# A change to a kernel

A Trainium2 kernel in raw Bass. Each change is traced through the code before it is run; then its result is given, and at the end why.

## The inputs

The reference program's inputs, by name, type and shape:

~~~text
L0_attn_x: float32 [4, 1024, 128]
L0_attn_w_qkv: float32 [384, 128]
L0_attn_b_qkv: float32 [384]
L0_attn_w_lepe: float32 [128, 1, 3]
L0_attn_b_lepe: float32 [128]
L0_ffn_g_shared: float32 [128]
L0_ffn_W1_s: float32 [2, 128, 512]
L0_ffn_b1_s: float32 [2, 512]
L0_ffn_W2_s: float32 [2, 512, 128]
L0_ffn_b2_s: float32 [2, 128]
L0_ffn_g_routed: float32 [128]
L0_ffn_W1_r: float32 [8, 128, 512]
L0_ffn_b1_r: float32 [8, 512]
L0_ffn_W2_r: float32 [8, 512, 128]
L0_ffn_b2_r: float32 [8, 128]
L0_ffn_centroids: float32 [128, 8]
~~~

## The kernel

This version passes the check below. Parts that the changes do not touch are left out, as marked.

~~~python
import concourse.bass as bass
from concourse import mybir
from contextlib import ExitStack
P = 128
C = 128
B, T = 4, 1024
NTOK = B * T
TILES = NTOK // P
BT = T // P
H, D = 16, 8
HG, J = 4, 4
GF = J * D
HID = 512
HT = HID // P
ES, ER = 2, 8
E = ES + ER
TOPK = 2
ROUTED = TOPK * NTOK // 512 + ER - 1
CH = 512
NCH = NTOK // CH
CT = CH // P
B1_AT, B2_AT = HID, HID + HT
W2_ROW = HID + HT + C
SCALE = float(D) ** -0.5
LN_EPS = 1e-5
RMS_EPS = 1.1920929e-07
F32 = mybir.dt.float32
F32R = mybir.dt.float32r
ALU = mybir.AluOpType
ACT = mybir.ActivationFunctionType
AX = mybir.AxisListType
def wait_apart(eng, sem, value, passed):
    eng.wait_ge(sem, value)
    eng.sem_inc(passed, 1)
class Chain:
    def __init__(self, eng, sem, base=0, passed=None):
        self.eng, self.sem, self.base, self.n, self.passed = eng, sem, base, 0, passed
    def did(self, ins):
        ins.then_inc(self.sem, 1)
        self.n += 1
        return ins
    def settle(self, apart=False):
        self.eng.wait_ge(self.sem, self.base + self.n)
        if apart:
            self.eng.sem_inc(self.passed, 1)
def prologue(nc, keep, ffn, io, psum):
    QT = BT
    STEPS = 6
    ZERO = ROUTED * C
    with ExitStack() as ctx:
        def sb(name, shape, dt=F32):
            return ctx.enter_context(nc.sbuf_tensor(name, shape, dt))
        def sem(name):
            return ctx.enter_context(nc.semaphore(name))
# ... lines 55 to 103 left out
        def _(sp):
            x_v = io["x"].rearrange("b (t p) c -> b p t c", p=P)
            for b in range(B):
                sp.dma_start(x_q[:, b, :, :], x_v[b, :, :, :]).then_inc(x_in[b], 16)
                if b == 0:
                    sp.dma_start(ident[:, :], io["ident"]).then_inc(const_in, 16)
                    sp.dma_start(gains[:, :], io["gains"]).then_inc(const_in, 16)
                    sp.dma_start(cent[:, :], io["cent"]).then_inc(const_in, 16)
                    sp.dma_start(ffn["rank"][:, :, :], io["rank"]).then_inc(const_in, 16)
            sp.dma_start(w1_in[:, :, :], io["w1"][:, 0:ES, :]).then_inc(w1_ld, 16)
            for k in ("before", "ones", "steps", "places"):
                sp.dma_start(ffn[k][:, :], io[k]).then_inc(count_in, 16)
            sp.dma_start(ffn["w2s"][:, :, :], io["w2"][:, 0:ES, :]).then_inc(ffn_in, 16)
            for k in ("wv", "cols", "gain_r"):
                sp.dma_start(ffn[k][:, :], io[k]).then_inc(ffn_in, 16)
            sp.wait_ge(zero_ok, 1)
            rows = ZERO // C
            blank = io["slots"].rearrange("(g p r) c -> g p (r c)", p=P, r=rows)
            for g in range(ROUTED * CH // (P * rows)):
                sp.dma_start(blank[g, :, :], zero[:, :]).then_inc(zero_st, 16)
            sp.wait_ge(zero_st, 16 * (ROUTED * CH // (P * rows)))
            sp.wait_ge(ffn_in, 64)
            sp.wait_ge(count_in, 64)
        @block.gpsimd
        def _(pool):
            nc.gpsimd.memset(zero[:, :], 0.0).then_inc(zero_ok, 1)
        @block.vector
        def _(dve):
            def batch(b):
                own_steps = Chain(dve, own, b * STEPS, passed)
                xb = x_q[:, b, :, :]
                dve.wait_ge(x_in[b], 16)
                for t in range(QT):
                    last = nc.vector.bn_stats(st[:, t, :], xb[:, t, :])
                own_steps.did(last)
                if b > 0:
                    low_parts(b - 1)
                own_steps.settle(apart=True)
                for t in range(QT):
                    last = nc.vector.bn_aggr(mv[:, t, :], st[:, t, :])
                own_steps.did(last)
                own_steps.settle()
                nc.vector.tensor_scalar(var_eps[:, :], mv[:, :, 1], LN_EPS, None, ALU.add).then_inc(var_ok, 1)
                dve.wait_ge(var_ok, b + 1)
                own_steps.did(nc.vector.reciprocal(rvar[:, :], var_eps[:, :]))
                own_steps.settle()
                own_steps.did(nc.vector.tensor_tensor(ms[:, :], mv[:, :, 1], rvar[:, :], ALU.mult))
                own_steps.settle()
                nc.vector.tensor_scalar(ms_eps[:, :], ms[:, :], RMS_EPS, None, ALU.add).then_inc(ms_ok, 1)
                dve.wait_ge(sd_ok, b + 1)
                own_steps.did(nc.vector.reciprocal(rstd[:, :], sd[:, :]))
                dve.wait_ge(rms_ok, b + 1)
                if b > 0:
                    dve.wait_ge(xr_ok, QT * b)
                own_steps.did(nc.vector.reciprocal(rrms[:, :], rms[:, :]))
                own_steps.settle()
                dve.sem_inc(rrms_ok, 1)
                for t in range(QT):
                    nc.vector.tensor_scalar(acc[:, b * QT + t, :], xb[:, t, :], mv[:, t, 0:1], rstd[:, t:t + 1],
                                            ALU.subtract, ALU.mult).then_inc(xn_ok, 1)
                assert own_steps.n == STEPS
            def low_parts(b):
                for h in range(2):
                    cols = slice(b * T + h * CH, b * T + (h + 1) * CH)
                    dve.wait_ge(xr_hi, 2 * b + h + 1)
                    nc.vector.scalar_tensor_tensor(ffn["xrl"][:, cols], tr_r[h][:, :], gains[:, 0:1],
                                                   ffn["xrh"][:, cols].bitcast(F32),
                                                   ALU.mult, ALU.subtract).then_inc(xrT_out, 1)
            dve.wait_ge(const_in, 16 * 4)
            for b in range(B):
                batch(b)
            for e in range(ES):
                dve.wait_ge(w1_hi, e + 1)
                nc.vector.tensor_tensor(ffn["w1l"][:, e, :], w1_in[:, e, :], ffn["w1h"][:, e, :].bitcast(F32),
                                        ALU.subtract).then_inc(w1_lo, 1)
            low_parts(B - 1)
        @block.scalar
        def _(act):
            act.wait_ge(const_in, 16 * 4)
            for b in range(B):
                act.wait_ge(var_ok, b + 1)
                nc.scalar.activation(sd[:, :], var_eps[:, :], ACT.Sqrt).then_inc(sd_ok, 1)
                act.wait_ge(ms_ok, b + 1)
                nc.scalar.activation(rms[:, :], ms_eps[:, :], ACT.Sqrt).then_inc(rms_ok, 1)
                act.wait_ge(rrms_ok, b + 1)
                for t in range(QT):
                    act.wait_ge(xn_ok, QT * b + t + 1)
                    nc.scalar.activation(xr_all[:, b * QT + t, :], acc[:, b * QT + t, :], ACT.Copy,
                                         scale=rrms[:, t:t + 1]).then_inc(xr_ok, 1)
                for h in range(2):
                    act.wait_ge(xnT_full, 2 * b + h + 1)
                    nc.scalar.activation(xnT[:, b * T + h * CH:b * T + (h + 1) * CH], tr_n[h][:, :],
                                         ACT.Copy).then_inc(xnT_out, 1)
                for h in range(2):
                    act.wait_ge(xrT_full, 2 * b + h + 1)
                    nc.scalar.activation(ffn["xrh"][:, b * T + h * CH:b * T + (h + 1) * CH], tr_r[h][:, :],
                                         ACT.Copy, scale=gains[:, 0:1]).then_inc(xr_hi, 1)
                if b == 1:
                    act.wait_ge(w1_ld, 16)
                    for e in range(ES):
                        nc.scalar.activation(ffn["w1h"][:, e, :], w1_in[:, e, :], ACT.Copy).then_inc(w1_hi, 1)
            act.wait_ge(logit_ok, 1)
            nc.scalar.activation(ffn["th"][:, :, :], logit[:, 0:TILES * ER].rearrange("p (t e) -> p t e", e=ER),
                                 ACT.Tanh, scale=0.5).then_inc(th_ok, 1)
            act.wait_ge(th_ok, 1)
        @block.tensor
        def _(pe):
            pe.wait_ge(const_in, 16 * 4)
            for b in range(B):
                for h in range(2):
                    pe.wait_ge(xn_ok, QT * b + 4 * (h + 1))
                    if b > 0:
                        pe.wait_ge(xnT_out, 2 * (b - 1) + h + 1)
                    for k in range(4):
                        last = nc.tensor.transpose(tr_n[h][:, k * P:(k + 1) * P], acc[:, b * QT + 4 * h + k, :],
                                                   ident[:, :])
                    last.then_inc(xnT_full, 1)
                for h in range(2):
                    pe.wait_ge(xr_ok, QT * b + 4 * (h + 1))
                    if b > 0:
                        pe.wait_ge(xrT_out, 2 * (b - 1) + h + 1)
                    for k in range(4):
                        last = nc.tensor.transpose(tr_r[h][:, k * P:(k + 1) * P], xr_all[:, b * QT + 4 * h + k, :],
                                                   ident[:, :])
                    last.then_inc(xrT_full, 1)
                pe.wait_ge(xnT_out, 2 * b + 2)
                for t in range(b * BT, (b + 1) * BT):
                    last = nc.tensor.matmul(logit[:, t * ER:(t + 1) * ER], xnT[:, t * P:(t + 1) * P], cent[:, :],
                                            start=True, stop=True)
            last.then_inc(logit_ok, 1)
def experts(nc, keep, ffn, io, psum):
    SHARED = NCH
    UNITS = SHARED + ROUTED
    LAG = 2
    HB = 4
    COUNT_AT, CONV_AT, TURN_AT = 4, 0, 5
    CONV_IN = {2: 0, 3: 1, 5: 2, 7: 3}
    SPARE, DEEP = 2, 3
    with ExitStack() as ctx:
        def sb(name, shape, dt=F32):
            return ctx.enter_context(nc.sbuf_tensor(name, shape, dt))
        def sem(name):
            return ctx.enter_context(nc.semaphore(name))
# ... lines 247 to 260 left out
        hit = sb("hit", [P, TILES, ER])
        pick = [sb(f"pick{i}", [P, TILES, ER]) for i in range(TOPK)]
        both = sb("both", [P, TILES, ER])
        part = sb("part", [P, TILES, ER])
        best = sb("best", [P, TILES])
        total = sb("total", [P, TILES])
        rtotal = sb("rtotal", [P, TILES])
        of_tile = sb("of_tile", [P, ER, TILES])
        running = sb("running", [P, ER, TILES])
        upto = sb("upto", [P, ER])
        count = sb("count", [P, ER])
        over = sb("over", [P, ER, BT])
        blocks = sb("blocks", [P, ER])
        blocks_upto = sb("blocks_upto", [P, ER])
        moved = sb("moved", [P, ER])
        past = sb("past", [P, ROUTED, ER])
        which = sb("which", [P, ROUTED])
        slot = sb("slot", [P, TILES, ER])
        slot_f = [sb(f"slot_f{i}", [P, TILES]) for i in range(TOPK)]
        nil = sb("nil", [P, TILES * ER])
        hid_ps = psum[0:HB]
        y_ps = psum[4:6]
        aux = [psum[6], psum[7]]
        passed = sem("f_passed")
        route = sem("f_route")
        both_ok = sem("f_both_ok")
        rank_full = sem("f_rank_full")
        listed = sem("f_listed")
        placed = sem("f_placed")
        ready = sem("f_ready")
        moved_in = sem("f_moved_in")
        x_in = [sem(f"f_x_in{i}") for i in range(DEEP)]
        w1_in = [sem(f"f_w1_in{i}") for i in range(DEEP)]
        w2_in = [sem(f"f_w2_in{i}") for i in range(DEEP)]
        aux_full = sem("f_aux_full")
        x_hi_ok = sem("f_x_hi_ok")
        x_lo_ok = sem("f_x_lo_ok")
        w_hi_ok = sem("f_w_hi_ok")
        w_lo_ok = sem("f_w_lo_ok")
        hid_full = sem("f_hid_full")
        gelu_ok = sem("f_gelu_ok")
        down_ok = sem("f_down_ok")
        y_out = sem("f_y_out")
        y_st = [sem(f"f_y_st{i}") for i in range(SPARE)]
        v_full = sem("f_v_full")
        v_ok = sem("f_v_ok")
        conv_own = sem("f_conv_own")
        conv_ok = sem("f_conv_ok")
        turn_full = sem("f_turn_full")
        turn_ok = sem("f_turn_ok")
        ident, xnT, acc, lep = keep["ident"], keep["xnT"], keep["acc"], keep["lep"]
        wv, cols = ffn["wv"], ffn["cols"]
        block = ctx.enter_context(nc.Block())
        def of(u):
            return ES * HT if u < SHARED else HT
        def hids_before(u):
            return ES * HT * min(u, SHARED) + HT * max(0, u - SHARED)
        def steps():
            return [(u, q) for u in range(UNITS) for q in range(of(u))]
        def next_at(u, q):
            return SHARED - 1 <= u < UNITS - 1 and q == (of(u) - 1 if u < SHARED else of(u) - 3)
        def batch_at(u, q, at):
            return CONV_IN.get(u) if q == at else None
        @block.sync
        def _(sp):
            x_v = io["slots"].rearrange("(k t p) c -> k p t c", p=P, t=CT)
            y_v = io["answers"].rearrange("(k t p) c -> k p t c", p=P, t=CT)
            e_now = [None] * DEEP
            def load_first(k):
                i = k % DEEP
                e_now[i] = sp.value_load(keep["expert"][0:1, k:k + 1], min_val=0, max_val=ER - 1)
                if k >= DEEP:
                    sp.wait_ge(x_lo_ok, k - DEEP + 1)
                    sp.wait_ge(w_lo_ok, k - DEEP + 1)
                sp.dma_start(w_raw[i][:, :], io["w1"][:, bass.ds(e_now[i] + ES, 1), :].rearrange("p a n -> p (a n)"))\
                  .then_inc(w1_in[i], 16)
                if k == 0:
                    sp.wait_ge(moved_in, 16 * TOPK * TILES)
                sp.dma_start(x_tok[i][:, :, :], x_v[k, :, :, :]).then_inc(x_in[i], 16)
            def load_second(k):
                i = k % DEEP
                if k >= DEEP:
                    sp.wait_ge(down_ok, hids_before(SHARED + k - DEEP + 1))
                    sp.wait_ge(y_out, SHARED + k - DEEP + 1)
                sp.dma_start(w_2[i][:, :], io["w2"][:, bass.ds(e_now[i] + ES, 1), :].rearrange("p a n -> p (a n)"))\
                  .then_inc(w2_in[i], 16)
            def store(k):
                sp.wait_ge(y_out, SHARED + k + 1)
                sp.dma_start(y_v[k, :, :, :], y_tok[k % SPARE][:, :, :]).then_inc(y_st[k % SPARE], 16)
            sp.wait_ge(listed, 1)
            for k in range(ROUTED + DEEP):
                if k < ROUTED:
                    load_first(k)
                if 1 <= k <= ROUTED:
                    load_second(k - 1)
                if k >= DEEP:
                    store(k - DEEP)
            for i in range(SPARE):
                sp.wait_ge(y_st[i], 16 * ((ROUTED + SPARE - 1 - i) // SPARE))
        @block.gpsimd
        def _(pool):
            pool.wait_ge(placed, 1)
            for t in range(TILES):
                for k in range(TOPK):
                    nc.gpsimd.indirect_dma_start(out=io["slots"], out_offset=bass.IndirectOffsetOnAxis(
                        ap=keep["slot"][:, k, t:t + 1], axis=0), in_=ffn["xr_all"][:, t, :], in_offset=None)\
                      .then_inc(moved_in, 16)
            pool.wait_ge(moved_in, 16 * TOPK * TILES)
        @block.tensor
        def _(pe):
            pe.sem_inc(passed, 1)
            def prepare(k):
                pe.wait_ge(x_in[k % DEEP], 16 * (k // DEEP + 1))
                if k == 0:
                    pe.wait_ge(turn_ok, 2 * B)
                elif k == 1:
                    pe.wait_ge(turn_ok, 2 * B)
                if k >= 2:
                    pe.wait_ge(x_lo_ok, k - 1)
                for t in range(CT):
                    last = nc.tensor.transpose(aux[k % 2][:, t * P:(t + 1) * P], x_tok[k % DEEP][:, t, :],
                                               ident[:, :])
                last.then_inc(aux_full, 1)
            def up(u, q):
                n = hids_before(u) + q
                bank = hid_ps[n % HB]
                if n >= HB:
                    pe.wait_ge(gelu_ok, n - HB + 1)
                if u < SHARED:
                    e, m = q // HT, slice(q % HT * P, (q % HT + 1) * P)
                    toks = slice(u * CH, (u + 1) * CH)
                    wh, wl, xh, xl = (ffn["w1h"][:, e, m], ffn["w1l"][:, e, m],
# ... lines 393 to 405 left out
            def down(u, q):
# ... lines 407 to 419 left out
                for t in range(CT):
                    last = nc.tensor.matmul(bank[:, t * P:(t + 1) * P], hidden[n % HB][:, t * P:(t + 1) * P], w2,
                                            start=q == 0 and t == 0, stop=q == of(u) - 1, skip_group_check=True)
                last.then_inc(down_ok, 1)
            def count():
                pe.wait_ge(both_ok, 1)
                flat = both[:, :, :].rearrange("p t e -> p (t e)")
                for i, lhs in enumerate(("before", "ones")):
                    nc.tensor.matmul(aux[i][:, 0:TILES * ER], ffn[lhs][:, :], flat, start=True, stop=True)\
                      .then_inc(rank_full, 1)
            def v_product(b):
                if b == 0:
                    pe.wait_ge(placed, 1)
                if b > 0:
                    pe.wait_ge(turn_ok, 2 * b)
                for h in range(2):
                    nc.tensor.matmul(aux[h][:, :], wv[:, :], xnT[:, b * T + h * CH:b * T + (h + 1) * CH],
                                     start=True, stop=True).then_inc(v_full, 1)
            def turn(b):
                pe.wait_ge(conv_ok, b + 1)
                pe.wait_ge(v_ok, 2 * b + 2)
                for h in range(2):
                    for t in range(CT):
                        last = nc.tensor.transpose(aux[h][:, t * P:(t + 1) * P],
                                                   lepe[:, (h * CT + t) * P:(h * CT + t + 1) * P], ident[:, :])
                    last.then_inc(turn_full, 1)
            order = steps()
            for i in range(len(order) + LAG):
                if i < len(order):
                    u, q = order[i]
                    up(u, q)
                    if u == 0 and q == COUNT_AT:
                        count()
                    if batch_at(u, q, CONV_AT) is not None:
                        v_product(CONV_IN[u])
                    if batch_at(u, q, TURN_AT) is not None:
                        turn(CONV_IN[u])
                    if next_at(u, q):
# ... lines 458 to 461 left out
        def _(act):
            order = steps()
            def split(k):
                i = k % SPARE
                act.wait_ge(w1_in[k % DEEP], 16 * (k // DEEP + 1))
                if k >= SPARE:
                    act.wait_ge(hid_full, hids_before(SHARED + k - SPARE + 1))
                nc.scalar.activation(w_hi[i][:, :], w_raw[k % DEEP][:, :], ACT.Copy).then_inc(w_hi_ok, 1)
                act.wait_ge(aux_full, k + 1)
                nc.scalar.activation(x_hi[i][:, :], aux[k % 2][:, :], ACT.Copy,
                                     scale=ffn["gain_r"][:, 0:1]).then_inc(x_hi_ok, 1)
            for n, (u, q) in enumerate(order):
                if u < SHARED:
                    bias = ffn["w2s"][:, q // HT, B1_AT + q % HT:B1_AT + q % HT + 1]
                else:
                    k = u - SHARED
                    bias = w_2[k % DEEP][:, B1_AT + q:B1_AT + q + 1]
                    if q == 0:
                        act.wait_ge(w2_in[k % DEEP], 16 * (k // DEEP + 1))
                act.wait_ge(hid_full, n + 1)
                if n >= HB:
                    act.wait_ge(down_ok, n - HB + 1)
                nc.scalar.activation(hidden[n % HB][:, :], hid_ps[n % HB][:, :], ACT.Gelu, bias=bias)\
                  .then_inc(gelu_ok, 1)
                if batch_at(u, q, CONV_AT + 1) is not None:
                    b = CONV_IN[u]
                    for h in range(2):
                        act.wait_ge(v_full, 2 * b + h + 1)
                        if b > 0:
                            act.wait_ge(conv_ok, b)
                        nc.scalar.activation(v_pad[:, 1 + h * CH:1 + (h + 1) * CH], aux[h][:, :],
                                             ACT.Identity, bias=cols[:, 4:5]).then_inc(v_ok, 1)
                if next_at(u, q):
                    split(u + 1 - SHARED)
        @block.vector
        def _(dve):
            nc.vector.memset(nil[:, :], 0.0).then_inc(ready, 1)
            dve.wait_ge(ready, 1)
            def over_experts(m):
                return m.rearrange("p (t a) -> p t a", a=1).broadcast_to([P, TILES, ER])
            r = Chain(dve, route)
            def step(ins):
                r.did(ins)
                r.settle()
                return ins
            step(nc.vector.tensor_scalar(score[:, :, :], ffn["th"][:, :, :], 0.5, 0.5, ALU.mult, ALU.add))
            for k in range(TOPK):
                src = score if k == 0 else left
                step(nc.vector.reduce_max(best[:, :], src[:, :, :], axis=AX.X))
                step(nc.vector.tensor_tensor(hit[:, :, :], src[:, :, :], over_experts(best[:, :]), ALU.is_ge))
                step(nc.vector.tensor_tensor(hit[:, :, :], hit[:, :, :], ffn["rank"][:, :, :], ALU.mult))
                step(nc.vector.reduce_max(best[:, :], hit[:, :, :], axis=AX.X))
                step(nc.vector.tensor_tensor(pick[k][:, :, :], hit[:, :, :], over_experts(best[:, :]), ALU.is_equal))
                if k == 0:
# ... lines 516 to 556 left out
                step(nc.vector.tensor_copy(keep["slot"][:, k, :], slot_f[k][:, :]))
# ... lines 558 to 568 left out
            def over_tiles(m):
                return m.rearrange("p (a c) -> p a c", a=1).broadcast_to([P, CT, C])
# ... lines 571 to 585 left out
            def split(k):
                i = k % SPARE
                dve.wait_ge(w_hi_ok, k + 1)
                nc.vector.tensor_tensor(w_lo[i][:, :], w_raw[k % DEEP][:, :], w_hi[i][:, :].bitcast(F32),
                                        ALU.subtract).then_inc(w_lo_ok, 1)
                dve.wait_ge(x_hi_ok, k + 1)
                nc.vector.scalar_tensor_tensor(x_lo[i][:, :], aux[k % 2][:, :], ffn["gain_r"][:, 0:1],
                                               x_hi[i][:, :].bitcast(F32),
                                               ALU.mult, ALU.subtract).then_inc(x_lo_ok, 1)
# ... lines 595 to 607 left out
            def take_turned(b):
                for h in range(2):
                    dve.wait_ge(turn_full, 2 * b + h + 1)
                    nc.vector.tensor_copy(lep[:, b * BT + h * CT:b * BT + (h + 1) * CT, :],
                                          aux[h][:, :].rearrange("p (t c) -> p t c", c=C)).then_inc(turn_ok, 1)
# ... lines 613 to 623 left out
def attention(nc, keep, io, psum):
    N = B * HG
    KT = T // P
    QH = T // CH
    SLOTS = QH * KT * J
    GROUPS = QH * KT
    HALVES = 2 * KT * J
    SB, MB = 3, 3
    W = 3 * GF
    ROWS = 32
    HI0, SECOND, THIRD, SHIFT = 0, D, 2 * D, 3 * D
    ROUNDS = 10
    LEAD = 45
    FRONT_STEPS, POOL_OUT = 12, 1
    POOL_STEPS = FRONT_STEPS + QH * POOL_OUT
    AT_SHIFT1, AT_QKV, AT_K, AT_Q, AT_SHIFT0, AT_LAST_OUT = 23, (13, 17), (3, 5), (9, 11), 54, 7
    GATHER_AT, ADD_AT, TANH_AT = 0, 8, 28
    with ExitStack() as ctx:
        def sb(name, shape, dt=F32):
            return ctx.enter_context(nc.sbuf_tensor(name, shape, dt))
        def sem(name):
            return ctx.enter_context(nc.semaphore(name))
# ... lines 646 to 670 left out
        picked = [sb(f"picked{i}", [P, KT, C]) for i in range(TOPK)]
# ... lines 672 to 709 left out
        picked_in = sem("a_picked_in")
# ... lines 711 to 718 left out
        def items(eng, body):
            for n in range(-2, N + 1):
                body(n, n % 2)
        def batch_of(n):
            return n // HG if 0 <= n < N and n % HG == 0 else None
        def has(n):
            if type(n) is not int:
                return True, True, True
            return 0 <= n < N, 0 <= n + 1 < N, n + 2 < N
        def after(n):
            return type(n) is not int or 1 <= n <= N
        def front(eng, api, f, par, own):
            eng.wait_ge(exp_f_ok, f + 1)
            wait_apart(eng, pre_ok, 2 * (f + 1), passed)
            qk = pre[:, :, 0:2 * GF]
            flat = feat[:, :, :, :].rearrange("p t j d -> p t (j d)")
            own.did(api.tensor_scalar(flat, qk, 0.0, None, ALU.max))
            own.did(api.tensor_scalar(expd[:, :, :], expd[:, :, :], 1.0, None, ALU.min))
            api.tensor_copy(v_raw[par][:, :, :, :].rearrange("p t j d -> p t (j d)"),
                            pre[:, :, 2 * GF:W]).then_inc(front_ok, 1)
# ... lines 739 to 751 left out
            own.settle(apart=True)
            if not (type(f) is int and f < 2):
                wait_apart(eng, raw_ok, 4 * (f - 1), passed)
            st = stage[par]
# ... lines 756 to 766 left out
        def turn(par, k):
            return k + 1 + (par == 0 and k < 2)
        def lone(n, s):
            return s - (SLOTS - LEAD) if type(n) is int and n == N - 1 and s >= SLOTS - LEAD else None
        def score_bank(n, par, s):
            if lone(n, s) is not None and lone(n, s) % (SB + MB) < MB:
                return m_ps[lone(n, s) % (SB + MB)]
            return s_ps[(s + par) % SB]
        def ahead(n, par, s):
            a, m, f = has(n)
            if s < SLOTS - LEAD:
                return (n, par, s + LEAD) if a else None
            return (n + 1, 1 - par, s + LEAD - SLOTS) if m else None
        def rounds_before(n):
            if type(n) is int and n < 1:
                return sum(len(schedule(i)) for i in range(-2, n))
            if type(n) is not int or n <= N - 2:
                return rounds_before(0) + ROUNDS * n - 1
            return rounds_before(n - 1) + len(schedule(n - 1))
        def round_bank(n, r):
            return psum[r] if r < len(psum) else shared_ps
        def schedule(n):
# ... lines 789 to 802 left out
            return [(*r, i) for i, r in enumerate(sorted(out, key=lambda r: r[0]))]
        def at(n, slot):
            return [(kind, part, rounds_before(n) + i) for s, kind, part, i in schedule(n) if s == slot]
        @block.sync
        def _(sp):
            for dst, src in ((w_all, "wqkv"), (bias, "bqkv"), (cosine, "cosine"), (sine, "sine")):
                sp.dma_start(dst[:, :, :], io[src]).then_inc(w_in if dst is w_all else const_in, 16)
            x_v = io["x"].rearrange("b (t p) c -> b p t c", p=P)
            out_v = io["out"].rearrange("b (h t p) (g f) -> p b g h t f", p=P, t=CT, f=GF)
            def body(n, par):
                a, m, f = has(n)
                b = batch_of(n + 1)
                if b is not None:
                    if b > 0:
                        sp.wait_ge(silu_ok, b)
                    sp.dma_start(x_b[:, :, :], x_v[b, :, :, :]).then_inc(x_b_in, 16)
                if m:
                    wait_apart(sp, raw_ok, 4 * (n + 1) + 4, passed)
                    if after(n):
                        sp.wait_ge(s_full, SLOTS * n)
                        sp.wait_ge(max_full, HALVES * n)
                    if n < 1:
                        sp.wait_ge(mask_ok, 2 * (n + 2))
                    for j in range(J):
                        rows = slice(j * ROWS, j * ROWS + SHIFT)
                        sp.dma_start(q_mask[1 - par][rows, j, :].bitcast(F32),
                                     q_raw[1 - par][rows, :].bitcast(F32)).then_inc(qmask_in[1 - par], 16)
                    for j in range(J):
                        sp.dma_start(k_mask[1 - par][j * ROWS:(j + 1) * ROWS, j, :].bitcast(F32),
                                     k_raw[1 - par][j * ROWS:(j + 1) * ROWS, :].bitcast(F32)).then_inc(kmask_in[1 - par], 16)
                if after(n):
                    store(n - 1, 1)
                if a:
                    place_shift(n, par, 1)
                    store(n, 0)
                if m:
                    place_shift(n + 1, 1 - par, 0)
            def place_shift(m, par, h):
                wait_apart(sp, shift_t_ok, 2 * m + h + 1, passed)
                sp.wait_ge(qmask_in[par], 16 * J * (m // 2 + 1))
                for j in range(J):
                    rows = slice(j * ROWS + SHIFT, j * ROWS + SHIFT + 2)
                    src = shift_t[h][j * 2 * CT:(j + 1) * 2 * CT, :].bitcast(F32)
                    sp.dma_start(q_raw[par][rows, h * CH:(h + 1) * CH].bitcast(F32),
                                 src).then_inc(shift_in[h], 16)
            def store(n, h):
                wait_apart(sp, res_ok, 2 * n + h + 1 + 2, passed)
                dst = out_v[:, bass.ds(n // HG, 1), bass.ds(n % HG, 1), h, :, :]
                sp.dma_start(dst.rearrange("p b g t f -> p (b g t) f"), result[h][:, :, :]).then_inc(res_st[h], 16)
            items(sp, body)
            for h in range(2):
                sp.wait_ge(res_st[h], 16 * (N + 1))
        @block.gpsimd
        def _(pool):
            pool.sem_inc(res_ok, 2)
            for i in range(2):
                pool.sem_inc(res_st[i], 16)
            for i in range(2):
                nc.gpsimd.memset(v_st[i][:, :, :, D:D + 1], 1.0).then_inc(v_pad_ok, 1)
                nc.gpsimd.memset(v_st[i][:, :, :, D + 1:ROWS], 0.0).then_inc(v_pad_ok, 1)
            for mask in (q_mask[0], k_mask[0]):
                nc.gpsimd.memset(mask[:, :, :].bitcast(F32), 0.0).then_inc(mask_ok, 1)
            pool.wait_ge(const_in, 48)
            def values(m, par):
                if not (type(m) is int and m < 2):
                    pool.wait_ge(pv_ok, GROUPS * (m - 1) + 2)
                wait_apart(pool, front_ok, 3 * m + 1, passed)
                nc.gpsimd.tensor_copy(v_st[par][:, :, :, 0:D].rearrange("p t j d -> p (t j) d"),
                                      v_raw[par][:, :, :, :].rearrange("p t j d -> p (t j) d")).then_inc(v_st_ok, 1)
            def gather(b):
                if b > 0:
                    pool.wait_ge(added, KT * TOPK * b)
                for k in range(TOPK):
                    for t in range(KT):
                        nc.gpsimd.indirect_dma_start(out=picked[k][:, t, :], out_offset=None, in_=io["answers"],
                                                     in_offset=bass.IndirectOffsetOnAxis(
                                                         ap=keep["slot"][:, k, b * KT + t:b * KT + t + 1], axis=0))\
                          .then_inc(picked_in, 16)
            def silu(b):
                ts = slice(b * KT, (b + 1) * KT)
                own = Chain(pool, silu_own, 3 * b)
                pool.wait_ge(tanh_ok, b + 1)
                own.did(nc.gpsimd.tensor_scalar(tanh_b[:, :, :], tanh_b[:, :, :], 0.5, 0.5, ALU.mult, ALU.add))
                own.settle()
                own.did(nc.gpsimd.tensor_tensor(acc[:, ts, :], acc[:, ts, :], tanh_b[:, :, :], ALU.mult))
                own.settle()
                own.did(nc.gpsimd.tensor_tensor(lep[:, ts, :], lep[:, ts, :], acc[:, ts, :], ALU.mult))
                own.settle()
                pool.wait_ge(x_b_in, 16 * (b + 1))
                nc.gpsimd.tensor_tensor(lep[:, ts, :], lep[:, ts, :], x_b[:, :, :], ALU.add).then_inc(silu_ok, 1)
                pool.wait_ge(silu_ok, b + 1)
            def combine(n, par, h, base):
                own = Chain(pool, pool_own, base, passed)
                pool.wait_ge(attn_ok, 2 * n + h + 1)
                if not (type(n) is int and n == 0):
                    pool.wait_ge(res_st[h], 16 * (n + 1))
                a_v = attn[h][:, :, :, :].rearrange("p t j d -> p t (j d)")
                ts = slice((n // HG) * KT + h * CT, (n // HG) * KT + (h + 1) * CT)
                fs = slice((n % HG) * GF, (n % HG + 1) * GF)
                gate = acc[:, ts, fs]
                own.did(nc.gpsimd.tensor_tensor(result[h][:, :, :], a_v, gate, ALU.mult))
                own.settle()
                nc.gpsimd.tensor_tensor(result[h][:, :, :], result[h][:, :, :],
                                        lep[:, ts, fs], ALU.add).then_inc(res_ok, 1)
            def own_front(n):
                return has(n)[2] and not (type(n) is int and n == -2)
            def steps_of(n):
                a, m, f = has(n)
                return POOL_OUT * (after(n) + a) + FRONT_STEPS * own_front(n)
            def steps_before(n):
                if type(n) is int and n < 1:
                    return sum(steps_of(i) for i in range(-2, n))
                if type(n) is not int or n <= N - 2:
                    return steps_before(0) + POOL_STEPS * n - POOL_OUT
                return steps_before(n - 1) + steps_of(n - 1)
            def body(n, par):
                a, m, f = has(n)
                base = steps_before(n)
                if type(n) is int and n == -1:
                    for mask in (q_mask[1], k_mask[1]):
                        nc.gpsimd.memset(mask[:, :, :].bitcast(F32), 0.0).then_inc(mask_ok, 1)
                if after(n):
                    combine(n - 1, 1 - par, 1, base)
                    base = base + POOL_OUT
                if own_front(n):
                    front(pool, nc.gpsimd, n + 2, par, Chain(pool, pool_own, base, passed))
                    base = base + FRONT_STEPS
                if m:
                    values(n + 1, 1 - par)
                if batch_of(n) is not None:
                    silu(batch_of(n))
                if batch_of(n + 1) is not None:
                    gather(batch_of(n + 1))
                if a:
                    combine(n, par, 0, base)
                    base = base + POOL_OUT
            items(pool, body)
        @block.tensor
        def _(pe):
            pe.wait_ge(stage_ok, 5)
            pe.wait_ge(v_pad_ok, 4)
            pe.sem_inc(pv_ok, 2)
            def score(n, par, s):
                qh, kt, j = s // (KT * J), s // J % KT, s % J
                if s == 0:
                    pe.wait_ge(kmask_in[par], 16 * J * (n // 2 + 1))
                if s in (0, SLOTS // 2):
                    pe.wait_ge(shift_in[qh], 16 * J * (n + 1))
                if lone(n, s) is None:
                    pe.wait_ge(exp_ok, SLOTS * n + turn(par, s))
                elif lone(n, s) < MB:
                    pe.wait_ge(max_ok, HALVES * (n + 3) + MB)
                else:
                    pe.wait_ge(exp_ok, SLOTS * n + s + 1 - MB)
                nc.tensor.matmul(score_bank(n, par, s)[:, :], k_mask[par][:, j, kt * P:(kt + 1) * P],
                                 q_raw[par][:, qh * CH:(qh + 1) * CH], start=True, stop=True).then_inc(s_full, 1)
            def weigh(n, par, g):
                kt = g % KT
                if g == 0:
                    pe.wait_ge(v_st_ok, n + 1)
                if kt == 0:
                    pe.wait_ge(pv_out, QH * n + g // KT + 1)
                pe.wait_ge(exp_ok, SLOTS * n + J * (g + 1) + SB)
                for j in range(J):
                    last = nc.tensor.matmul(pv_ps[j * ROWS:(j + 1) * ROWS, :], v_st[par][:, kt, j, :],
                                            prob[g % 2][:, j, :], start=kt == 0, stop=kt == KT - 1)
                last.then_inc(pv_ok, 1)
            def maxima(m, par, k):
                qt, j, kh = k // 2 // J, k // 2 % J, k % 2
                if k == 0:
                    pe.wait_ge(qmask_in[par], 16 * J * (m // 2 + 1))
                    pe.wait_ge(raw_ok, 4 * (m + 1))
                pe.wait_ge(max_ok, HALVES * (m + 2) + turn(par, k))
                nc.tensor.matmul(m_ps[(k + par) % MB][:, :], q_mask[par][:, j, qt * P:(qt + 1) * P],
                                 k_raw[par][:, kh * CH:(kh + 1) * CH], start=True, stop=True).then_inc(max_full, 1)
            def rounds(n, par, slot):
                for kind, part, r in at(n, slot):
                    bank = round_bank(n, r)
                    if kind == "qkv" and n == -2:
# ... lines 982 to 995 left out
                    for t in range(CT):
                        tile = part * CT + t
                        if kind == "qkv":
                            last = nc.tensor.matmul(bank[:, t * W:(t + 1) * W], xnT[:, (f // HG * KT + tile) * P:(f // HG * KT + tile + 1) * P],
                                                    w_all[:, f % HG, :], start=True, stop=True)
                            continue
                        dst = bank[:, t * P:(t + 1) * P]
                        if kind == "out":
                            last = nc.tensor.transpose(dst, pv_sb[:, t * P:(t + 1) * P], ident[:, :])
                            continue
                        st = stage[1 - par]
                        heads = slice(J, 2 * J) if kind == "k" else slice(0, J)
                        last = nc.tensor.matmul(dst, st[:, tile, heads, :].rearrange("p j r -> p (j r)"),
                                                ident_r[:, :], start=True, stop=True)
                    last.then_inc(round_full, 1)
            def body(n, par):
                a, m, f = has(n)
                for s in range(SLOTS):
                    if a:
                        score(n, par, s)
                    if ahead(n, par, s):
                        maxima(*ahead(n, par, s))
                    if a and s % J == 2 and s > J:
                        weigh(n, par, s // J - 1)
                    if s == 2 and after(n):
                        weigh(n - 1, 1 - par, GROUPS - 1)
                    rounds(n, par, s)
            items(pe, body)
        @block.scalar
        def _(act):
            act.sem_inc(exp_ok, SB)
            def soften(n, par, s):
                qh, kt, j = s // (KT * J), s // J % KT, s % J
                if j == 0:
                    act.wait_ge(pv_ok, GROUPS * n + s // J + 1)
                act.wait_ge(s_full, SLOTS * n + s + 1)
                nc.scalar.activation(prob[s // J % 2][:, j, :], score_bank(n, par, s)[:, :], ACT.Exp, scale=SCALE)\
                  .then_inc(exp_ok, 1)
            def rounds(n, par, slot):
                for kind, part, r in at(n, slot):
                    bank = round_bank(n, r)
                    if kind == "qkv" and part == 1:
                        act.wait_ge(pre_ok, 2 * (n + 3))
                        if not (type(n) is int and n < -1):
                            act.wait_ge(front_ok, 3 * (n + 2))
                        nc.scalar.activation(expd[:, :, :], pre[:, :, 0:2 * GF], ACT.Exp).then_inc(exp_f_ok, 1)
                    if kind == "shift":
                        m = n + (part == 0)
                        act.wait_ge(round_full, r + 1)
                        if not (type(m) is int and m == 0):
                            act.wait_ge(shift_in[part], 16 * J * m)
                        nc.scalar.activation(shift_t[part][:, :], bank[0:J * 2 * CT, 0:P], ACT.Copy).then_inc(shift_t_ok, 1)
                        act.wait_ge(shift_t_ok, 2 * m + part + 1)
                        act.sem_inc(round_free, 1)
                    if kind in ("k", "q"):
                        act.wait_ge(round_full, r + 1)
                        if kind == "k" and after(n):
                            act.wait_ge(max_full, HALVES * n)
                            act.wait_ge(kmask_in[1 - par], 16 * J * ((n + 1) // 2))
                        if kind == "q" and after(n):
                            act.wait_ge(s_full, SLOTS * n)
                            act.wait_ge(qmask_in[1 - par], 16 * J * ((n + 1) // 2))
                        nc.scalar.activation({"k": k_raw, "q": q_raw}[kind][1 - par][:, part * CH:(part + 1) * CH],
                                             bank[:, :], ACT.Copy).then_inc(raw_ok, 1)
                        act.wait_ge(raw_ok, 4 * (n + 1) + 2 * (kind == "q") + part + 1)
                        act.sem_inc(round_free, 1)
            def body(n, par):
                a, m, f = has(n)
                for s in range(SLOTS):
                    if a:
                        soften(n, par, s)
                    if s == TANH_AT and batch_of(n) is not None:
                        b = batch_of(n)
                        act.wait_ge(added, KT * TOPK * (b + 1))
                        if b > 0:
                            act.wait_ge(silu_ok, b)
                        nc.scalar.activation(tanh_b[:, :, :], acc[:, b * KT:(b + 1) * KT, :], ACT.Tanh,
                                             scale=0.5).then_inc(tanh_ok, 1)
                    rounds(n, par, s)
            items(act, body)
        @block.vector
        def _(dve):
# ... lines 1078 to 1086 left out
            def largest(m, par, k):
# ... lines 1088 to 1092 left out
                if (k + 1) % (HALVES // 2) == 0:
# ... lines 1094 to 1105 left out
                    nc.vector.tensor_tensor(lo, whole, hi.bitcast(F32), ALU.subtract).then_inc(shift_ok, 1)
            def rounds(n, par, slot):
                for kind, part, r in at(n, slot):
                    bank = round_bank(n, r)
# ... lines 1110 to 1132 left out
            def add_picked(b, i):
                k, t = i // KT, i % KT
                if i == 0:
                    dve.wait_ge(picked_in, 16 * KT * TOPK * (b + 1))
                if i == KT:
                    dve.wait_ge(added, KT * TOPK * b + KT)
                tile = b * KT + t
                nc.vector.scalar_tensor_tensor(acc[:, tile, :], picked[k][:, t, :], keep["gate"][:, k, tile:tile + 1],
                                               acc[:, tile, :], ALU.mult, ALU.add).then_inc(added, 1)
            def take_values(n, h):
                dve.wait_ge(pv_ok, GROUPS * n + (h + 1) * KT + 2)
                nc.vector.tensor_copy(pv_sb[:, :], pv_ps[:, :]).then_inc(pv_out, 1)
# ... lines 1145 to 1159 left out
def build(nc, io):
    with ExitStack() as ctx:
        keep = {
            "ident": ctx.enter_context(nc.sbuf_tensor("ident", [P, P], F32)),
            "xnT": ctx.enter_context(nc.sbuf_tensor("xnT", [P, NTOK], F32)),
            "acc": ctx.enter_context(nc.sbuf_tensor("acc", [P, TILES, C], F32)),
            "lep": ctx.enter_context(nc.sbuf_tensor("lep", [P, TILES, C], F32)),
            "gate": ctx.enter_context(nc.sbuf_tensor("gate", [P, TOPK, TILES], F32)),
            "slot": ctx.enter_context(nc.sbuf_tensor("slot_i", [P, TOPK, TILES], mybir.dt.uint32)),
            "expert": ctx.enter_context(nc.sbuf_tensor("expert", [P, ROUTED], mybir.dt.int32)),
        }
        io["slots"] = nc.dram_tensor("slots", [ROUTED * CH, C], F32).ap()
        io["answers"] = nc.dram_tensor("answers", [ROUTED * CH, C], F32).ap()
        with ExitStack() as c2:
            psum = [c2.enter_context(nc.psum_tensor(f"ps{i}", [P, 512], F32)) for i in range(8)]
            ffn = {k: c2.enter_context(nc.sbuf_tensor(k, [P, NTOK], F32R)) for k in ("xrh", "xrl")}
            ffn |= {k: c2.enter_context(nc.sbuf_tensor(k, [P, ES, HID], F32R)) for k in ("w1h", "w1l")}
# ... lines 1177 to 1179 left out
            ffn |= {k: c2.enter_context(nc.sbuf_tensor(k, [P, *n], F32)) for k, n in small.items()}
            prologue(nc, keep, ffn, io, psum)
            experts(nc, keep, ffn, io, psum)
        with ExitStack() as c3:
            psum = [c3.enter_context(nc.psum_tensor(f"pa{i}", [P, 512], F32)) for i in range(8)]
            attention(nc, keep, io, psum)
def kernel(**inputs):
# ... lines 1187 to 1192 left out
    def lay(x):
        return np.ascontiguousarray(x)
# ... lines 1195 to 1201 left out
    def table(f):
        return lay(f(ang).astype(np.float32).reshape(BT, P, D // 2).transpose(1, 0, 2))
# ... lines 1204 to 1227 left out
    io = {k: nc.dram_tensor(f"in_{k}", v.shape, mybir.dt.from_np(v.dtype), kind="ExternalInput").ap()
          for k, v in arrays.items()}
    io["out"] = nc.dram_tensor("out", (B, T, C), F32, kind="ExternalOutput").ap()
# ... lines 1231 to 1234 left out
~~~

## The check

Each version is built for the chip and then run in the instruction-level simulator with its race detector on. The run must end, and the outputs must be finite and agree with the reference within bounds. A version can fail by a data race, a semaphore race, a deadlock, NaN or inf, wrong values, a read of memory that it has not written, or a refusal by the build. The simulator fills memory that was never written with NaN and refuses most reads of bytes that still belong to an earlier tile. The race detector takes semaphore waits and drains, with what follows from them, as order. Queue order serves between TensorE's matmuls and transposes, except in the row-tile case below; on another engine it does not order a compute instruction's write after an earlier compute instruction's read, whatever the distance. It also counts as data races, when nothing orders them, two engines on one PSUM bank and 32-partition quadrant, reads included; two matmuls from different row tiles of one tiling mode into one bank and quadrant; and two Pool instructions in which different Q7 cores both read or both write the same 16 partitions, the cores being counted from each operand's start partition. A wait on an engine's compute instruction covers its earlier compute instructions. Most reads of SBUF or PSUM bytes last written under another tensor's name are refused, padding included.

## Change 1, to the kernel above

~~~diff
--- before.py
+++ after.py
@@ -288,7 +288,7 @@
         listed = sem("f_listed")
         placed = sem("f_placed")
         ready = sem("f_ready")
-        moved_in = sem("f_moved_in")
+        moved_in = [sem(f"f_moved_in{i}") for i in range(TOPK)]
         x_in = [sem(f"f_x_in{i}") for i in range(DEEP)]
         w1_in = [sem(f"f_w1_in{i}") for i in range(DEEP)]
         w2_in = [sem(f"f_w2_in{i}") for i in range(DEEP)]
@@ -335,7 +335,8 @@
                 sp.dma_start(w_raw[i][:, :], io["w1"][:, bass.ds(e_now[i] + ES, 1), :].rearrange("p a n -> p (a n)"))\
                   .then_inc(w1_in[i], 16)
                 if k == 0:
-                    sp.wait_ge(moved_in, 16 * TOPK * TILES)
+                    for j in range(TOPK):
+                        sp.wait_ge(moved_in[j], 16 * TILES)
                 sp.dma_start(x_tok[i][:, :, :], x_v[k, :, :, :]).then_inc(x_in[i], 16)
             def load_second(k):
                 i = k % DEEP
@@ -362,10 +363,13 @@
             pool.wait_ge(placed, 1)
             for t in range(TILES):
                 for k in range(TOPK):
+                    if t > 0:
+                        pool.wait_ge(moved_in[k], 16 * t)
                     nc.gpsimd.indirect_dma_start(out=io["slots"], out_offset=bass.IndirectOffsetOnAxis(
                         ap=keep["slot"][:, k, t:t + 1], axis=0), in_=ffn["xr_all"][:, t, :], in_offset=None)\
-                      .then_inc(moved_in, 16)
-            pool.wait_ge(moved_in, 16 * TOPK * TILES)
+                      .then_inc(moved_in[k], 16)
+            for k in range(TOPK):
+                pool.wait_ge(moved_in[k], 16 * TILES)
         @block.tensor
         def _(pe):
             pe.sem_inc(passed, 1)
@@ -869,15 +873,23 @@
                 wait_apart(pool, front_ok, 3 * m + 1, passed)
                 nc.gpsimd.tensor_copy(v_st[par][:, :, :, 0:D].rearrange("p t j d -> p (t j) d"),
                                       v_raw[par][:, :, :, :].rearrange("p t j d -> p (t j) d")).then_inc(v_st_ok, 1)
-            def gather(b):
+            def gather(b, first, last):
                 if b > 0:
                     pool.wait_ge(added, KT * TOPK * b)
-                for k in range(TOPK):
-                    for t in range(KT):
-                        nc.gpsimd.indirect_dma_start(out=picked[k][:, t, :], out_offset=None, in_=io["answers"],
-                                                     in_offset=bass.IndirectOffsetOnAxis(
-                                                         ap=keep["slot"][:, k, b * KT + t:b * KT + t + 1], axis=0))\
-                          .then_inc(picked_in, 16)
+                for i in range(first, last):
+                    k, t = i // KT, i % KT
+                    nc.gpsimd.indirect_dma_start(out=picked[k][:, t, :], out_offset=None, in_=io["answers"],
+                                                 in_offset=bass.IndirectOffsetOnAxis(
+                                                     ap=keep["slot"][:, k, b * KT + t:b * KT + t + 1], axis=0))\
+                      .then_inc(picked_in, 16)
+                    if i % 2 == 1:
+                        pool.wait_ge(picked_in, 16 * (KT * TOPK * b + i + 1))
+            def gathers(n):
+                if n == -1:
+                    gather(0, 0, KT * TOPK)
+                elif n > 0 and n % HG > 0 and n // HG + 1 < B:
+                    cuts = (0, 6, 10, KT * TOPK)
+                    gather(n // HG + 1, cuts[n % HG - 1], cuts[n % HG])
             def silu(b):
                 ts = slice(b * KT, (b + 1) * KT)
                 own = Chain(pool, silu_own, 3 * b)
@@ -931,8 +943,7 @@
                     values(n + 1, 1 - par)
                 if batch_of(n) is not None:
                     silu(batch_of(n))
-                if batch_of(n + 1) is not None:
-                    gather(batch_of(n + 1))
+                gathers(n)
                 if a:
                     combine(n, par, 0, base)
                     base = base + POOL_OUT
~~~

### Trace

1. The diff, hunk by hunk.
- `moved_in` in `experts` becomes a list of `TOPK` = 2 semaphores, `f_moved_in0` and `f_moved_in1`.
- `load_first(0)` on SP waits for each at `16 * TILES` = 512, in place of one wait at 1024.
- The Pool scatter loop waits `moved_in[k] >= 16*t` before each scatter with t > 0, increments `moved_in[k]`, and ends with two waits at 512.
- `gather(b)` in `attention` becomes `gather(b, first, last)`. It touches `picked[k]`, `io["answers"]`, `keep["slot"]` and `picked_in`, and waits on `picked_in` after every odd `i`.
- `gathers(n)` spreads batches 1 to 3 over three items each, with cuts 0, 6, 10, 16.
- Pool's `body` calls `gathers(n)` instead of `gather(batch_of(n + 1))`.

2. Scatter counts. TILES = 4096/128 = 32.
- t=0: k=0 and k=1 issue with no wait; each semaphore heads for 16.
- t=1: k=0 waits `moved_in[0] >= 16`, met only by the full count of t=0, k=0; then k=1 does the same on its own semaphore.
- t=16: the wait is at 256, the sum of sixteen earlier scatters.
- t=31: the wait is at 496, and the last increment brings 512.

Can a wait be met by a different increment? The next increment on `moved_in[k]` is issued only after the wait, so one scatter at most is in flight per semaphore. The Trainium skill's DMA page warns that two DMAs in flight on one semaphore can fill an intermediate count early; here each intermediate wait has all issued increments as its target. No semaphore race arises.

3. Can the scatters stall? Each one's wait depends only on an earlier scatter by the same Pool queue, which is issued already. `placed` precedes the loop as before. SP issues the first `w1` load, then waits 512 on each semaphore; nothing in the scatter loop waits for SP. Both totals are 2*32*16 = 1024 split evenly, so both waits are reached. There is no cycle.

4. Does the first slot read still follow every scatter? `sp.dma_start(x_tok[i]..., x_v[k...])` for k=0 is behind both 512 waits, and later k follow on the same SP stream, so all 64 scatters have landed. The scatter's source `xr_all` and index `keep["slot"]` are unchanged. The zero fill ended at `sp.wait_ge(zero_st, ...)` in the earlier block. Two scatters, k=0 and k=1, may still overlap, but they carry different slot indices, and the old loop let more overlap. Their completion is covered by the final Pool waits before the block closes, so no increment lands after `moved_in` is given up.

5. Semaphore room. One more is held in `experts`, whose printed list stays under fifty. The core has 256, of which some are reserved, and the list stays under fifty, so this closes at once.

6. Which items call a gather? KT = T//P = 8, so KT*TOPK = 16, HG = 4, N = 16, and `items` runs n from -2 to 16 as plain ints.
- n=-2: `gathers` tests n == -1, then n > 0; nothing.
- n=-1: `gather(0, 0, 16)`, the same item as the old `batch_of(0)`.
- n=0: nothing.
- n=1: `gather(1, 0, 6)`; n=2: `gather(1, 6, 10)`; n=3: `gather(1, 10, 16)`.
- n=5,6,7: batch 2. n=9,10,11: batch 3.
- n=13,14,15: `n // HG + 1` = 4, not below B = 4. n=16: remainder 0.

Each batch has indices 0 to 15 exactly once. For i=5: k=0, t=5; i=6: k=0, t=6; i=10: k=1, t=2; i=15: k=1, t=7. This is the old order.

7. The odd-index waits. Batch 0: after i=1 the wait is 32, after i=3 it is 64, after i=15 it is 256. Batch 1, n=1: after i=1 the wait is 16*(16+2) = 288, after i=5 it is 352. n=2: after i=7, 384; after i=9, 416. n=3: after i=15, 512. Batch 3 ends at 1024. All cuts are even, so every part ends on an awaited pair, and every target is the sum of all increments issued so far. Could one member of a pair meet the wait for another? Both are needed to reach the number, and the next pair starts afterwards. No alternative increment exists.

8. Does DVE's consumer wait remain sound? `add_picked(b, 0)` waits `picked_in >= 256*(b+1)`. Batch 1's first increment comes at Pool n=1, behind `pool.wait_ge(added, 16)`. Those 16 `added` increments come from DVE instructions after its 256 wait, so no batch 1 increment can race with that wait. Batches 2 and 3 are held by 32 and 48.

9. Moving the writes earlier: can n=1's gather overwrite `picked` while batch 0 is still being read? The old gather ran at n=3; now i=0..5 run at n=1. Each call repeats `pool.wait_ge(added, KT * TOPK * b)`, here 16. `added` is incremented by every `scalar_tensor_tensor` reading `picked`, 16 per batch, and 16 is reached only when all of batch 0's reads have completed. The DVE page's relaxed ordering is no concern, since completion increments are awaited. The write after read closes on that line.

10. Could waiting on `added` at n=1 deadlock? Pool at n=0 already runs `silu(0)`, which waits `tanh_ok >= 1`; ACT issues that tanh only after `act.wait_ge(added, 16)`. So the count stands before Pool reaches n=1. The same holds at 5 with 32 and at 9 with 48. The DVE placement in its item is left out, but ACT's printed line suffices here.

11. Could the completion waits hang Pool? They depend on DMAs already issued, which read `answers`, finished in the previous block through SP's `y_st` waits. DVE for batch 1 needs 512, supplied by Pool's n=3 part, before `combine(3, 1, 0)`, the same place as the old gather. The gather gains no wait on DVE's later work.

12. Pool's neighbours. At n=1, the preceding `values(2, 0)` writes `v_st`; the following `combine(1, 1, 0, base)` uses `result[0]`, `attn`, `acc`, `lep`. None overlaps `picked`. `base` and `steps_of` count `pool_own` increments only; gathers add none, so the chain numbers stand. All operands are the earlier indirect form, with one [P, 1] index column and a [P, C] destination.

13. Weighing. The riskiest new access is the batch 1 write into `picked` at n=1, closed by `pool.wait_ge(added, KT * TOPK * b)`, with ACT's `added` wait before tanh ruling out a cycle. The new waits ask for full sums only. Left-out lines of `body` in DVE are not needed beyond this. The forecast is a pass, with slower Pool issue the only effect.

Verdict before the run: it passes the check (chance of passing: 94 in 100).

### Result

The version passed the check. It also gave the right result on a Trainium2 chip.

## Why change 1 passed

A near version deadlocked:

~~~text
DeadlockException: Deadlock detected!
simulate(): machine quiescent with 18 timeline(s) still parked — deadlock:
  core 0 I-11984: parked on SemWait { wait: SyncWait { sync_type: semaphore, id: 170, ant_name: Some("a_round_full"), wait_mode: sem_ge_imm, wait_value: Some(10), wait_reg: None }, receive_overhead_ns: 8 }
  core 0 I-14996: parked on SemWait { wait: SyncWait { sync_type: semaphore, id: 181, ant_name: Some("a_max_full"), wait_mode: sem_ge_imm, wait_value: Some(50), wait_reg: None }, receive_overhead_ns: 7 }
[cut]
~~~

From that version to this one:

~~~diff
--- before.py
+++ after.py
@@ -888,5 +888,5 @@
                 if n == -1:
                     gather(0, 0, KT * TOPK)
-                elif n % HG > 0 and n // HG + 1 < B:
+                elif n > 0 and n % HG > 0 and n // HG + 1 < B:
                     cuts = (0, 6, 10, KT * TOPK)
                     gather(n // HG + 1, cuts[n % HG - 1], cuts[n % HG])
~~~

The easiest place to break is the choice of items in `gathers(n)`. `items` starts at n=-2. In Python -2 % 4 = 2 and -2 // 4 + 1 = 0, so without `n > 0` the second branch calls `gather(0, cuts[1], cuts[2])`, that is `gather(0, 6, 10)`. With b=0 nothing holds it back. It issues i=6 and i=7, worth 32 on `picked_in`, and then waits for 16 * (0 + 7 + 1) = 128. Pool is the only incrementer and sits at that wait, so it never returns. The deciding rule comes from the code: a wait must not exceed what can be issued before it.

The message agrees: quiescent with 18 timelines parked. The Pool wait is not in the printed part. The shown waits, `a_round_full` at 10 and `a_max_full` at 50, are likely downstream: Pool never reaches `front` for item 1 at n=-1, which later rounds need.

With `n > 0`, n=-2 does nothing and n=-1 gathers all 16 of batch 0. The parts 0–6, 6–10 and 10–16 then run in order, so every wait equals the increments issued so far. Writing `picked` earlier is safe through `pool.wait_ge(added, KT * TOPK * b)`. The scatter waits likewise ask for full sums on separate semaphores.

The trace in hindsight. The forecast was right. Step 6 decided it: it ran n=-2 through the guard and listed each batch's indices once and in order. Step 7's targets recount correctly (32, 256; 288, 352; 384, 416; 512; 1024), as do the 512 totals of steps 2 and 3. Step 13 ranks the early `picked` write as the riskiest place; the near run shows that the guard on negative items was the one that broke. Step 4's "different slot indices" rests on the left-out routing lines, and step 13's slower issue is not run. The pass settles for the simulator that the early waits on `added` close no cycle, as step 10 argued; the chip run separately gave the right result.

To carry over. When work is spread over loop items by `%` and `//`, and a cumulative wait follows it, evaluate the guard at the negative warm-up items too and compare each wait with the increments issued by then.
